# A change to a kernel

A Trainium2 kernel in raw Bass. Each change is traced through the code before it is run; then its result is given, and at the end why.

## The inputs

From the reference program:

~~~python
kernel_name = 'mk_early_fusion_embed_d1_tok_img768_r4_b86a06'
~~~

The reference program's inputs, by name, type and shape:

~~~text
x: float32 [8, 3, 112, 112]
x_txt: int32 [8, 512]
L0_tok_W_proj: float32 [192, 768]
L0_tok_b_proj: float32 [192]
L0_tok_gamma: float32 [192]
L0_tok_beta: float32 [192]
L0_txt_emb: float32 [8000, 192]
L0_txt_Wq: float32 [4, 192, 192]
L0_txt_bq: float32 [4, 192]
L0_txt_Wk: float32 [4, 192, 192]
L0_txt_bk: float32 [4, 192]
L0_txt_Wv: float32 [4, 192, 192]
L0_txt_bv: float32 [4, 192]
L0_txt_Wo: float32 [4, 192, 192]
L0_txt_bo: float32 [4, 192]
L0_txt_g1: float32 [4, 192]
L0_txt_bn1: float32 [4, 192]
L0_txt_W1: float32 [4, 192, 768]
L0_txt_bw1: float32 [4, 768]
L0_txt_W2: float32 [4, 768, 192]
L0_txt_bw2: float32 [4, 192]
L0_txt_g2: float32 [4, 192]
L0_txt_bn2: float32 [4, 192]
L0_attn_W_qkv: float32 [2304, 192]
L0_attn_scale: float32 [12]
L0_attn_W_out: float32 [192, 768]
L0_attn_b_out: float32 [192]
L0_ffn_gate_w: float32 [192, 8]
L0_ffn_w_up: float32 [8, 192, 768]
L0_ffn_b_up: float32 [8, 768]
L0_ffn_w_down: float32 [8, 768, 192]
L0_ffn_b_down: float32 [8, 192]
~~~

## The kernel

This version passes the check below. Parts that the changes do not touch are left out, as marked.

~~~python
import numpy as np
import concourse.bass as bass
from concourse import mybir
from contextlib import ExitStack
F32 = mybir.dt.float32
F32R = mybir.dt.float32r
BF16 = mybir.dt.bfloat16
I32 = mybir.dt.int32
U32 = mybir.dt.uint32
ALU = mybir.AluOpType
ACT = mybir.ActivationFunctionType
AX = mybir.AxisListType.X
B, IMG, TXT, D = 8, 49, 512, 192
N = IMG + TXT
P = 128
KC = 96
EPS = 1e-5
LAYERS, H1, DK = 4, 12, 16
FF = 768
H2, DH = 12, 64
EXPERTS = 8
VOCAB = 8000
BIG = 987654321.0
BASE = 16
# ... lines 25 to 29 left out
def embed_phase(nc, dram, tokens):
    TILES = B * TXT // P
# ... lines 32 to 34 left out
        sb = lambda n, s, d=F32: ctx.enter_context(nc.sbuf_tensor(n, s, d))
        sem = lambda n: ctx.enter_context(nc.semaphore(n))
        ids = sb("ids", [P, TILES], I32)
# ... lines 38 to 44 left out
        rows = sb("tok_rows", [P, 3, D])
# ... lines 46 to 54 left out
        ids_in, loaded, gathered, mm, dve, pool, stored = (
            sem(n) for n in ("ids_in", "tok_loaded", "gathered", "tok_mm", "tok_dve", "tok_pool", "tok_stored"))
        tick = sem("tok_tick")
        block = ctx.enter_context(nc.Block())
# ... lines 59 to 75 left out
        def _(g):
            g.wait_ge(dve, 4)
            for i in range(TILES):
                g.indirect_dma_start(words[:, i, :], None, dram["emb"],
                                     bass.IndirectOffsetOnAxis(ap=idu[:, i:i + 1], axis=0)).then_inc(gathered, 16)
            g.wait_ge(dve, 4 + 3 * IT)
            nc.gpsimd.memset(half[:, :], -0.5).then_inc(pool, 1)
            g.wait_ge(pool, 1)
            rsqrt_steps(nc, g, tick, rstd[0:98, :], mv[0:98, :, 1], var_eps[0:98, :], half[0:98, :], pool, 2)
            g.wait_ge(gathered, 16 * TILES)
            g.wait_ge(loaded, 64)
            for i in range(4):
                v = words[:, :, :].rearrange("p (b i) d -> p i b d", i=4)[:, i, :, :]
                nc.gpsimd.tensor_tensor(v, v, pos[:, i:i + 1, :].to_broadcast([P, B, D]), ALU.add).then_inc(pool, 1)
        @block.tensor
        def _(pe):
            pe.wait_ge(loaded, 64)
            for i in range(IT):
                for k in range(KT):
                    last = nc.tensor.matmul(ps[i][0:98, 0:D], patches[:, k, 98 * i:98 * i + 98], wproj[:, k, :],
                                            start=(k == 0), stop=(k == KT - 1))
                last.then_inc(mm, 1)
# ... lines 98 to 123 left out
RING = 3
def spread(main, side):
    out, done = [], 0
    for i, step in enumerate(main):
        out.append(step)
        due = len(side) * (i + 1) // len(main)
        out, done = out + side[done:due], due
    return out
class Counts:
    def __init__(self, steps, jobs, on_act, on_dve, start=None, first_job=0):
        self.steps, self.on_dve, self.first_job = steps, on_dve, first_job
        number = lambda kinds: {s: n for n, s in enumerate(x for x in steps if x[0] in kinds)}
        self.jobs = number(jobs)
# ... lines 137 to 142 left out
    def value(self, turn, name, step, turns_back=0):
        fixed = self.start[name] + self.tables[name][step] + 1 - turns_back * self.total(name)
        return turn * self.total(name) + fixed if self.looped else fixed
    looped = False
    def buffer(self, step):
        return (self.jobs[step] + self.first_job) % RING
    def freed(self, turn, step):
        j, order = self.jobs[step], list(self.jobs)
        if j < RING and not self.looped:
            return None
        before = order[j - RING]
        name = "dve" if before[0] in self.on_dve else "act"
        return name, self.value(turn, name, before, turns_back=1 if j < RING else 0)
class Region:
    def __init__(self, stage, past, steps, base, turn0, free, looped=False):
        self.stage, self.names, added = stage, stage.names, stage.added
        self.steps, self.turn0, self.looped, self.base, self.skip = steps, turn0, looped, base, len(past)
        every = self.every = past + steps
        self.where, self.sums = {}, {n: [0] for n in self.names}
        for i, step in enumerate(every):
# ... lines 163 to 165 left out
        free, used, opened, self.buffer, self.before = list(free), {}, {}, {}, {}
        self.free_at_start = None
        for i, step in enumerate(every):
# ... lines 169 to 185 left out
    def reached(self, it, name, i):
        fixed = self.base[name] + self.sums[name][i + 1] - self.sums[name][self.skip]
        return it * self.total(name) + fixed if self.looped else fixed
    def done(self, it, name, step, now):
        before = [i for i in self.where.get(step, []) if i < now + self.skip]
        return self.reached(it, name, before[-1]) if before else None
    def freed(self, it, now):
        i = self.before.get(now)
        if i is None:
            return None
        name = "dve" if self.every[i][0] in self.stage.on_dve else "act"
        return name, self.reached(it, name, i)
# ... lines 198 to 200 left out
ON_DVE = ("qk", "v", "max", "nt", "wo", "ft", "f2")
PARTS = {"v": 2, "wo": 2, "f1": 2, "f2": 4}
GROUP = 2
def half_steps(s, without=""):
# ... lines 205 to 215 left out
        step = next(left[k])
# ... lines 217 to 228 left out
    return step[0] not in PARTS or step[-1] == PARTS[step[0]] - 1
def first_part(step):
    return step[0] not in PARTS or step[-1] == 0
# ... lines 232 to 236 left out
def added(name, step):
    kind = step[0]
    if name == "pool":
        if kind == "split":
            return 4 if step[1] == "both" else 2
        return {"tx": 3, "wo": 2, "f2": 2, "res": 1, "ln": 3 if kind == "ln" and step[2] == 1 else 2}.get(kind, 0) * last_part(step)
    if name == "ln":
        return {"nt": 1, "wo": 8, "f2": 8, "ln": 4}.get(kind, 0) * last_part(step)
    return int(kind in {"mm": JOBS + ("pv",), "act": ON_ACT, "dve": ON_DVE}[name] and last_part(step))
class Encoder:
    names, on_dve = ("mm", "act", "dve", "ln", "pool"), ON_DVE
    added = staticmethod(added)
    @staticmethod
    def job(step):
        return None if step[0] not in JOBS else step[:-1] if step[0] in PARTS else step
    closes = staticmethod(last_part)
def encoder_phase(nc, dram, tokens):
# ... lines 254 to 264 left out
    with ExitStack() as ctx:
        sb = lambda n, s, d=F32: ctx.enter_context(nc.sbuf_tensor(n, s, d))
        sem = lambda n: ctx.enter_context(nc.semaphore(n))
        two = lambda n, s, d=F32: [sb(f"{n}{i}", s, d) for i in range(2)]
        ident = sb("ident", [P, P])
        raw = {"wqk": sb("wqk", [P, 2, 2 * D]), "w1": sb("w1", [P, 2, FF])}
        wqk, w1 = ([sb(f"{n}_{part}", raw[n].shape, F32R) for part in ("hi", "lo")] for n in ("wqk", "w1"))
# ... lines 272 to 277 left out
        rows = sb("enc_rows", [P, 6, D])
        h_in = two("h_in", [P, 4, D])
# ... lines 280 to 307 left out
        ring = [ctx.enter_context(nc.psum_tensor(f"ring{i}", [P, 2, 512], F32)) for i in range(RING)]
        acc = [ctx.enter_context(nc.psum_tensor(f"acc{i}", [P, 512], F32)) for i in range(2)]
        qk_dram = [nc.dram_tensor(f"qk_scratch{s}", [2, 2 * D, TXT], F32, kind="Internal").ap() for s in range(2)]
        fixed_in, mm, act, dve, ln, pool = (sem(n) for n in ("fixed_in", "mm", "act", "dve", "ln", "pool"))
# ... lines 312 to 314 left out
        h_loaded, res_in, spilled, max_in, stored = ([sem(f"{n}{s}") for s in range(2)] for n in
                                                     ("h_loaded", "res_in", "spilled", "max_in", "stored"))
        stacked = [[sem(f"stacked{s}_{g}") for g in range(3)] for s in range(2)]
        ones_set, tick = sem("ones_set"), sem("tick")
        h_dram = tokens[0:B * N, :].rearrange("(b n) d -> b n d", n=N)[:, IMG:N, :].rearrange(
            "b (i p) d -> b p i d", p=P)
        sems = {"mm": mm, "act": act, "dve": dve, "ln": ln, "pool": pool}
# ... lines 322 to 327 left out
        CHUNKS = ((P, slice(0, P)), (D - P, slice(P, D)))
        block = ctx.enter_context(nc.Block())
# ... lines 330 to 522 left out
                def link(ins):
                    at[0] += 1
                    ins.then_inc(ln, 1)
                    v.wait_ge(ln, ln_value())
# ... lines 527 to 719 left out
            def store(R, it, s, batch, now):
                await_step(sp, R, it, "pool", ("ln", s, 2), now)
                sp.sem_inc(tick, 1)
                sp.dma_start(h_dram[batch], h_out[:, :, :]).then_inc(stored[s], 16)
# ... lines 724 to 821 left out
TILES = [(i, min(P, N - P * i)) for i in range((N + P - 1) // P)]
# ... lines 823 to 829 left out
def batch_steps(without=""):
# ... lines 831 to 844 left out
    steps = [(k, next(left[k])) for k in A_ORDER]
    ahead = lambda x: x[0] in ("t", "ln") or x in (("lse", 0), ("maxt", 0)) or (
        x[0] in ("max", "sum") and x[1] < GH) or (x[0] == "qk" and x[2] < GH)
# ... lines 848 to 854 left out
class Attention:
    names, on_dve = ("mm", "act", "dve", "pool"), ("qk", "v", "maxt", "wo")
    on_pe = ("t", "qk", "v", "max", "maxt", "exp", "wo")
    @staticmethod
    def job(step):
        return ("max",) + step[1:] if step[0] == "sum" else step if step[0] in Attention.on_pe else None
    @staticmethod
    def closes(step):
        return step[0] != "max"
    @staticmethod
    def added(name, step):
        kind = step[0]
        if name == "pool":
            return int(kind == "exp" and step[1] % 2 == 1)
        if name == "act" and kind == "qk":
            return 2
        return int(kind in {"mm": Attention.on_pe + ("pv",), "act": ("t", "sum", "lse", "maxt", "exp"),
                            "dve": ("qk", "v", "max", "lse", "maxt", "take", "wo")}[name])
def flat(buf):
    return buf[:, :, :].rearrange("p a b -> p (a b)")[:, 512 - 2 * P:1024]
# ... lines 875 to 881 stand in the diff
    R_SECOND = Region(Attention, A_AHEAD + A_FIRST, A_BODY, R_FIRST.end(), 1, range(RING))
    R_LOOP = Region(Attention, A_BODY, A_BODY, R_SECOND.end(), 2, R_SECOND.free_at_start, looped=True)
# ... lines 884 to 888 left out
    with ExitStack() as ctx:
        sb = lambda n, s, d=F32: ctx.enter_context(nc.sbuf_tensor(n, s, d))
        sem = lambda n: ctx.enter_context(nc.semaphore("a_" + n))
        ident = sb("a_ident", [P, P])
# ... lines 893 to 901 left out
        xT = xT_and_shift[0:KC, :, :]
# ... lines 903 to 919 left out
        ring = [ctx.enter_context(nc.psum_tensor(f"a_ring{i}", [P, 2, 512], F32)) for i in range(RING)]
        acc = ctx.enter_context(nc.psum_tensor("a_acc", [P, 2, 512], F32))
        fixed_in, ready, loaded, loaded_again, mm, act, dve, ln, pool, stored = (sem(n) for n in (
# ... lines 923 to 929 stand in the diff
        def await_step(engine, R, it, name, step, now):
            value = R.done(it, name, step, now)
            if value is not None:
                engine.wait_ge(sems[name], value)
        def next_batch(R, h):
            return 1 if h < GH else 0
        block = ctx.enter_context(nc.Block())
        @block.sync
        def _(sp):
# ... lines 939 to 983 left out
            for dst, src in ((ident[:, :], dram["ident"]), (wqk[:, :, :], dram["a_wqk"]), (wv[:, :, :], dram["a_wv"]),
                             (wo[:, :, :], dram["a_wo"]), (b_out[:, :, :], dram["a_bout"].partition_broadcast(P)),
                             (scales[:, :], dram["a_scale"].partition_broadcast(P))):
                sp.dma_start(dst, src).then_inc(fixed_in, 16)
# ... lines 988 to 991 left out
            with sp.Fori(0, LOOPS) as it:
                steps(R_LOOP, it)
# ... lines 994 to 999 stand in the diff
                sp.wait_ge(placed[p], 48 * B)
        @block.gpsimd
# ... lines 1002 to 1126 left out
        def _(sc):
            def steps(R, it):
                for now, step in enumerate(R.steps):
# ... lines 1130 to 1157 left out
                    elif kind == "maxt":
                        g = step[1]
                        if g or R is not R_AHEAD:
                            sc.wait_ge(max_in[(g - 1) % GROUPS], per_batch(R, it, 32, 32))
                        nc.scalar.activation(shift_hi, flat(buf)[0:GH, 0:N], ACT.Copy).then_inc(act, 1)
                    elif kind == "exp":
                        h, i = step[1:]
                        r = TILES[i][1]
                        if h % 2 == 0:
# ... lines 1167 to 1172 stand in the diff
                steps(R, 0)
            with sc.Fori(0, LOOPS) as it:
# ... lines 1175 to 1261 left out
            for R in (R_FINAL, R_CLOSE):
                steps(R, 0)
# ... lines 1264 to 1273 stand in the diff
    assert turns * GT == T_ALL
    with ExitStack() as ctx:
        sb = lambda n, s, d=F32: ctx.enter_context(nc.sbuf_tensor(n, s, d))
# ... lines 1277 to 1283 stand in the diff
        logits = sb("r_logits", [P, GT, EXPERTS])
        stats = sb("r_stats", [P, GT, 6])
        mv = sb("r_mv", [P, GT, 2])
        rstd = sb("r_rstd", [P, GT])
        var_eps = sb("r_var_eps", [P, GT])
# ... lines 1289 to 1305 stand in the diff
                sp.dma_start(h[:, :, :], rows(fused, it)).then_inc(loaded, 16)
                sp.wait_ge(ln, it * (3 * GT) + (BASE + 3 * GT))
                sp.dma_start(rows(normed, it), xn[:, :, :]).then_inc(kept, 16)
# ... lines 1309 to 1315 stand in the diff
            with g.Fori(0, turns) as it:
                g.wait_ge(ln, it * (3 * GT) + (BASE + 2 * GT))
                rsqrt_steps(nc, g, tick, rstd[:, :], mv[:, :, 1], var_eps[:, :], half[:, :], rst, it * 2 + 1)
        @block.tensor
        def _(pe):
            pe.wait_ge(fixed_in, 32)
            with pe.Fori(0, turns) as it:
# ... lines 1323 to 1328 left out
                pe.wait_ge(xt_done, it + (BASE + 1))
                pe.wait_ge(lg_done, it + BASE)
                for i in range(GT):
                    for c in range(2):
                        last = nc.tensor.matmul(ps_g[:, EXPERTS * i:EXPERTS * i + EXPERTS], xT[:, c, P * i:P * i + P],
                                                gate_w[:, c, :], start=(c == 0), stop=(c == 1))
# ... lines 1335 to 1349 stand in the diff
                v.wait_ge(loaded, it * 16 + 16)
                for i in range(GT):
                    nc.vector.bn_stats(stats[:, i, :], h[:, i, :]).then_inc(ln, 1)
                v.wait_ge(ln, it * (3 * GT) + (BASE + GT))
# ... lines 1354 to 1356 left out
                v.wait_ge(rst, it * 2 + 2)
                v.wait_ge(kept, it * 32 + BASE)
                for i in range(GT):
                    nc.vector.tensor_scalar(xn[:, i, :], h[:, i, :], mv[:, i, 0:1], rstd[:, i:i + 1],
# ... lines 1361 to 1367 stand in the diff
        sem = lambda n: ctx.enter_context(nc.semaphore("p_" + n))
        logits = sb("p_logits", [P, T, E])
# ... lines 1370 to 1373 left out
        over = sb("p_over", [P, T, E, E])
# ... lines 1375 to 1378 left out
        before = sb("p_before", [P, P])
        ones = sb("p_ones", [P, P])
        run = [sb(f"p_run{k}", [P, T, E]) for k in range(2)]
        place = sb("p_place", [P, T, E])
        prod = [sb(f"p_prod{k}", [P, T, E]) for k in range(2)]
        slot_f = sb("p_slot_f", [P, 2, T])
        levels = sb("p_levels", [P, MOST])
        numbers = sb("p_numbers", [P, NBLOCKS])
        lane = sb("p_lane", [P, 1])
# ... lines 1388 to 1390 left out
        cum = sb("p_cum", [P, E, E])
        ends = sb("p_ends", [P, E])
# ... lines 1393 to 1404 stand in the diff
        def _(v):
            at = [0]
            def link(ins, name=None):
                at[0] += 1
                ins.then_inc(done, 1)
                v.wait_ge(done, at[0])
                if name:
                    progress[name] = at[0]
            tt = nc.vector.tensor_tensor
# ... lines 1414 to 1420 stand in the diff
            v.wait_ge(exp_done, 1)
# ... lines 1422 to 1424 left out
            for e in range(E):
                mine = lambda n: pr[:, :, e:e + 1].to_broadcast([P, T, n])
                if e:
                    ins = tt(over[:, :, e, 0:e], pr[:, :, 0:e], mine(e), ALU.is_ge)
# ... lines 1429 to 1432 left out
            for k in range(2):
                ins = nc.vector.tensor_scalar(is_k[k][:, :, :], rank[:, :, :], float(k), None, ALU.is_equal)
            link(ins)
            for k in range(2):
                ins = tt(is_k[k][:, :, :], is_k[k][:, :, :], per_tile(valid), ALU.mult)
            link(ins)
            link(tt(sel[:, :, :], is_k[0][:, :, :], is_k[1][:, :, :], ALU.add), "selected")
            for k in range(2):
# ... lines 1441 to 1447 stand in the diff
            a, d = 0, 1
# ... lines 1449 to 1463 left out
            for k in range(2):
                ins = tt(prod[k][:, :, :], is_k[k][:, :, :], place[:, :, :], ALU.mult)
            link(ins)
            for k in range(2):
                ins = nc.vector.tensor_reduce(slot_f[:, k, :], prod[k][:, :, :], AX, ALU.add)
            link(ins)
            link(nc.vector.tensor_copy(slot[:, :, :], slot_f[:, :, :]), "slots")
# ... lines 1471 to 1481 stand in the diff
            for dst, src in ((valid[:, :], dram["valid"]), (before[:, :], dram["before"]), (lane[:, :], dram["lane"]),
                             (levels[:, :], dram["levels"].partition_broadcast(P)),
# ... lines 1484 to 1493 stand in the diff
            nc.scalar.activation(ex[:, :, :], logits[:, :, :], ACT.Exp).then_inc(exp_done, 1)
        @block.tensor
        def _(pe):
            pe.wait_ge(fixed_in, 96)
            pe.wait_ge(done, progress["selected"])
            rhs = sel[:, :, :].rearrange("p t e -> p (t e)")
            nc.tensor.matmul(ps[0][:, 0:T * E], before[:, :], rhs, start=True, stop=True)
# ... lines 1501 to 1711 stand in the diff
    a = {k: np.asarray(v) for k, v in inputs.items()}
# ... lines 1713 to 1727 left out
    chunks = lambda w: w.reshape(w.shape[:-2] + (2, KC, w.shape[-1])).swapaxes(-3, -2)
# ... lines 1729 to 1758 left out
    arrays, dram = {}, {}
    for name, value in laid.items():
        arrays[f"in_{name}"] = con(value)
        dram[name] = nc.dram_tensor(f"in_{name}", value.shape, mybir.dt.from_np(value.dtype), kind="ExternalInput").ap()
# ... lines 1763 to 1766 left out
~~~

## The check

Each version is built for the chip and then run in the instruction-level simulator with its race detector on. The run must end, and the outputs must be finite and agree with the reference within bounds. A version can fail by a data race, a semaphore race, a deadlock, NaN or inf, wrong values, a read of memory that it has not written, or a refusal by the build. The simulator fills memory that was never written with NaN and refuses most reads of bytes that still belong to an earlier tile.

## Change 1, to the kernel above

~~~diff
--- before.py
+++ after.py
@@ -875,7 +875,7 @@
 def rows_of(t, b):
     v = t[0:t.shape[0] // N * N, :].rearrange("(b n) d -> b n d", n=N)
     return (v[:, 0:4 * P, :].rearrange("b (i p) d -> b p i d", p=P)[b], v[:, 4 * P:N, :][b])
-def attention_phase(nc, dram, tokens, fused):
+def attention_phase(nc, dram, tokens, fused, table):
     start = {n: BASE for n in Attention.names}
     R_AHEAD = Region(Attention, [], A_AHEAD, start, -1, range(RING))
     R_FIRST = Region(Attention, A_AHEAD, A_FIRST, R_AHEAD.end(), 0, range(RING))
@@ -923,7 +923,7 @@
             "fixed_in", "ready", "loaded", "loaded_again", "mm", "act", "dve", "ln", "pool", "stored"))
         placed = [sem(f"placed{p}") for p in range(PAIRS)]
         max_in = [sem(f"max_in{g}") for g in range(GROUPS)]
-        rst, pool_res, tick = sem("rst"), sem("pool_res"), sem("tick")
+        rst, pool_res, tick, made = sem("rst"), sem("pool_res"), sem("tick"), sem("made")
         sems = {"mm": mm, "act": act, "dve": dve, "pool": pool}
         def per_batch(R, it, each, more):
             return it * each + (R.turn0 * each + more)
@@ -994,6 +994,7 @@
             for R in (R_FINAL, R_CLOSE):
                 steps(R, 0)
             sp.wait_ge(stored, 32 * B + BASE)
+            sp.wait_ge(made, 16 * 7)
             for g in range(GROUPS):
                 sp.wait_ge(max_in[g], 32 * B)
             for p in range(PAIRS):
@@ -1167,6 +1168,14 @@
                             await_step(sc, R, it, "mm", ("pv", (h // 2 - 1) % PAIRS, i), now)
                         nc.scalar.activation(probs[i][0:r, h % 2, :], flat(buf)[0:r, 0:N], ACT.Exp).then_inc(act, 1)
             sc.sem_inc(act, BASE)
+            rows = table[:, :].rearrange("(e p) c -> p e c", p=P)
+            up = dram["wup_rows"].rearrange("(e k) (c f) -> c k e f", e=EXPERTS, c=2)
+            for dst, src in ((rows[0:KC, :, 0:FF], up[0]), (rows[KC:P, :, 0:FF], up[1, 0:P - KC]),
+                             (rows[0:D - P, :, FF:2 * FF], up[1, P - KC:KC]), (rows[D - P:P, :, FF:2 * FF], up[1, P - KC:KC]),
+                             (rows[:, :, WDOWN:BDOWN], dram["wdown_rows"].rearrange("(e p) c -> p e c", p=P)),
+                             (rows[:, :, BDOWN:BUP], dram["bdown"].partition_broadcast(P)),
+                             (rows[:, :, BUP:ROW], dram["bup_rows"].rearrange("(e p) c -> p e c", p=P))):
+                sc.dma_start(dst, src).then_inc(made, 16)
             sc.wait_ge(fixed_in, 96)
             sc.wait_ge(ready, 5)
             for R in (R_AHEAD, R_FIRST, R_SECOND):
@@ -1264,10 +1273,13 @@
 T_ALL = (B * N + P - 1) // P
 R_LAST = B * N - P * (T_ALL - 1)
 GT = 12
-BLOCK = 2 * P
+BLOCK = 4 * P
 NBLOCKS = (2 * B * N + EXPERTS * (BLOCK - 1)) // BLOCK
-PLACES = 4
-NBLOCKS += -NBLOCKS % PLACES
+XW = 208
+TABLES, XS = 3, 2
+LANES, CHUNKS = 102, 4
+WDOWN, BDOWN, BUP = 2 * FF, 2 * FF + 6 * D, 2 * FF + 7 * D
+ROW = BUP + 6
 MOST = (B * N + BLOCK - 1) // BLOCK
 def route_phase(nc, dram, fused, normed, logits_dram, slots_in):
     turns = T_ALL // GT
@@ -1277,7 +1289,8 @@
         sem = lambda n: ctx.enter_context(nc.semaphore("r_" + n))
         ident = sb("r_ident", [P, P])
         gate_w = sb("r_gate_w", [KC, 2, EXPERTS])
-        zeros = sb("r_zeros", [P, 1, D])
+        zeros = sb("r_zeros", [P, 4, XW])
+        lane = sb("r_lane", [P, 1])
         h = sb("r_h", [P, GT, D])
         xn = sb("r_xn", [P, GT, D])
         xT = sb("r_xT", [KC, 2, GT * P])
@@ -1289,17 +1302,18 @@
         half = sb("r_half", [P, GT])
         ps_t = ctx.enter_context(nc.psum_tensor("r_ps_t", [P, 2, GT * P], F32))
         ps_g = ctx.enter_context(nc.psum_tensor("r_ps_g", [P, 512], F32))
-        fixed_in, zeroed, padded, filled, loaded, ln, rst, mm_t, mm_g, xt_done, lg_done, kept, tick = (
-            sem(n) for n in ("fixed_in", "zeroed", "padded", "filled", "loaded", "ln", "rst", "mm_t", "mm_g", "xt", "lg",
+        fixed_in, lane_in, zeroed, padded, filled, loaded, ln, rst, mm_t, mm_g, xt_done, lg_done, kept, tick = (
+            sem(n) for n in ("fixed_in", "lane_in", "zeroed", "padded", "filled", "loaded", "ln", "rst", "mm_t", "mm_g", "xt", "lg",
                              "kept", "tick"))
-        rows = lambda t, k: t[:, :].rearrange("(g i p) d -> g p i d", p=P, i=GT)[k]
+        rows = lambda t, k: t[0:P * T_ALL, :].rearrange("(g i p) d -> g p i d", p=P, i=GT)[k]
         block = ctx.enter_context(nc.Block())
         @block.sync
         def _(sp):
             sp.dma_start(ident[:, :], dram["ident"]).then_inc(fixed_in, 16)
             sp.dma_start(gate_w[:, :, :], dram["gate_w"]).then_inc(fixed_in, 16)
+            sp.dma_start(lane[:, :], dram["lane"]).then_inc(lane_in, 16)
             sp.wait_ge(zeroed, 1)
-            sp.dma_start(fused[B * N:P * T_ALL, :], zeros[0:P - R_LAST, 0, :]).then_inc(padded, 16)
+            sp.dma_start(fused[B * N:P * T_ALL, :], zeros[0:P - R_LAST, 0, 0:D]).then_inc(padded, 16)
             sp.wait_ge(padded, 16)
             with sp.Fori(0, turns) as it:
                 sp.wait_ge(ln, it * (3 * GT) + BASE)
@@ -1309,7 +1323,7 @@
                 sp.wait_ge(lg_done, it + (BASE + 1))
                 sp.dma_start(rows(logits_dram, it), logits[:, :, :]).then_inc(kept, 16)
             sp.wait_ge(kept, 32 * turns + BASE)
-            sp.wait_ge(filled, 16)
+            sp.wait_ge(filled, 16 * NBLOCKS)
         @block.gpsimd
         def _(g):
             nc.gpsimd.memset(half[:, :], -0.5)
@@ -1335,15 +1349,18 @@
                 last.then_inc(mm_g, 1)
         @block.scalar
         def _(sc):
-            sc.wait_ge(zeroed, 1)
-            sc.dma_start(slots_in[:, :].rearrange("(p n) d -> p n d", p=P),
-                         zeros[:, :, :].to_broadcast([P, NBLOCKS * BLOCK // P, D])).then_inc(filled, 16)
+            sc.wait_ge(zeroed, 2)
+            for n in range(NBLOCKS):
+                sc.dma_start(slots_in[n * BLOCK:(n + 1) * BLOCK, :].rearrange("(p i) d -> p i d", i=4), zeros[:, :, :]).then_inc(filled, 16)
             with sc.Fori(0, turns) as it:
                 sc.wait_ge(mm_t, it + 1)
                 nc.scalar.activation(xT[:, :, :], ps_t[0:KC, :, :], ACT.Copy).then_inc(xt_done, 1)
         @block.vector
         def _(v):
             nc.vector.memset(zeros[:, :, :], 0.0).then_inc(zeroed, 1)
+            v.wait_ge(zeroed, 1)
+            v.wait_ge(lane_in, 16)
+            nc.vector.tensor_scalar(zeros[:, :, D], lane[:, :].to_broadcast([P, 4]), float(2 * B * N), None, ALU.add).then_inc(zeroed, 1)
             for s in (ln, xt_done, lg_done, kept):
                 v.sem_inc(s, BASE)
             with v.Fori(0, turns) as it:
@@ -1361,7 +1378,7 @@
                                             ALU.subtract, ALU.mult).then_inc(ln, 1)
                 v.wait_ge(mm_g, it + 1)
                 nc.vector.tensor_copy(logits[:, :, :].rearrange("p i e -> p (i e)"), ps_g[:, 0:GT * EXPERTS]).then_inc(lg_done, 1)
-def place_phase(nc, dram, logits_dram, normed, slots_in, expert_rows, weight, slot):
+def place_phase(nc, dram, logits_dram, normed, slots_in, which):
     E, T = EXPERTS, T_ALL
     with ExitStack() as ctx:
         sb = lambda n, s, d=F32: ctx.enter_context(nc.sbuf_tensor(n, s, d))
@@ -1393,12 +1410,12 @@
         base = sb("p_base", [P, E])
         past = sb("p_past", [P, NBLOCKS, E])
         owner = sb("p_owner", [P, NBLOCKS])
-        rows_f = sb("p_rows_f", [P, 3, NBLOCKS])
-        rows_i = sb("p_rows_i", [P, NBLOCKS, 3], U32)
-        xn = sb("p_xn", [P, T, D])
+        slot = sb("p_slot", [P, 2, T], U32)
+        token = sb("p_token", [P, T])
+        xn = [sb(f"p_xn{k}", [P, T, XW]) for k in range(2)]
         ps = [ctx.enter_context(nc.psum_tensor(f"p_ps{k}", [P, 512], F32)) for k in range(2)]
-        fixed_in, lg_in, xn_in, done, exp_done, mm, kept, scattered = (
-            sem(n) for n in ("fixed_in", "lg_in", "xn_in", "done", "exp", "mm", "kept", "scattered"))
+        fixed_in, lg_in, xn_in, done, exp_done, mm, scattered = (
+            sem(n) for n in ("fixed_in", "lg_in", "xn_in", "done", "exp", "mm", "scattered"))
         block = ctx.enter_context(nc.Block())
         progress = {}
         @block.vector
@@ -1414,7 +1431,12 @@
             per_tile = lambda t: t[:, :].rearrange("p (i a) -> p i a", a=1).to_broadcast([P, T, E])
             nc.vector.memset(ones[:, :], 1.0)
             nc.vector.memset(over[:, :, :, :], 0.0)
+            for k in range(2):
+                ins = nc.vector.memset(xn[k][:, :, D + 2:XW], 0.0)
+            link(ins)
             v.wait_ge(fixed_in, 96)
+            link(nc.vector.tensor_scalar(token[:, 0:NBLOCKS], numbers[:, :], float(P), lane[:, 0:1], ALU.mult, ALU.add))
+            link(nc.vector.tensor_scalar(token[:, NBLOCKS:T], token[:, 0:T - NBLOCKS], float(P * NBLOCKS), None, ALU.add))
             v.wait_ge(lg_in, 16)
             link(nc.vector.tensor_reduce(top[:, :], logits[:, :, :], AX, ALU.max))
             link(tt(logits[:, :, :], logits[:, :, :], per_tile(top), ALU.subtract), "shifted")
@@ -1441,7 +1463,8 @@
                 ins = tt(prod[k][:, :, :], is_k[k][:, :, :], pr[:, :, :], ALU.mult)
             link(ins)
             for k in range(2):
-                ins = nc.vector.tensor_reduce(weight[:, k, :], prod[k][:, :, :], AX, ALU.add)
+                nc.vector.tensor_scalar(xn[k][:, :, D], token[:, :], 2.0, float(k), ALU.mult, ALU.add)
+                ins = nc.vector.tensor_reduce(xn[k][:, :, D + 1], prod[k][:, :, :], AX, ALU.add)
             link(ins)
             v.wait_ge(mm, 1)
             link(nc.vector.tensor_copy(run[0][:, :, :].rearrange("p t e -> p (t e)"), ps[1][:, 0:T * E]))
@@ -1471,11 +1494,8 @@
             link(tt(past[:, :, :], ends[:, :].rearrange("p (a e) -> p a e", a=1).to_broadcast([P, NBLOCKS, E]),
                     numbers[:, :].rearrange("p (n a) -> p n a", a=1).to_broadcast([P, NBLOCKS, E]), ALU.is_le))
             link(nc.vector.tensor_reduce(owner[:, :], past[:, :, :], AX, ALU.add))
-            link(nc.vector.tensor_scalar(rows_f[:, 2, :], owner[:, :], float(E - 1), None, ALU.min))
-            for k, per in enumerate((KC, P)):
-                ins = nc.vector.tensor_scalar(rows_f[:, k, :], rows_f[:, 2, :], float(per), lane[:, 0:1], ALU.mult, ALU.add)
-            link(ins)
-            link(nc.vector.tensor_copy(rows_i[:, :, :].rearrange("p n k -> p k n"), rows_f[:, :, :]), "rows")
+            link(nc.vector.tensor_scalar(owner[:, :], owner[:, :], float(E - 1), float(P), ALU.min, ALU.mult))
+            link(nc.vector.tensor_scalar(which[:, :], owner[:, :], lane[:, 0:1], None, ALU.add))
         @block.sync
         def _(sp):
             sp.dma_start(logits[:, :, :], logits_dram[:, :].rearrange("(t p) e -> p t e", p=P)).then_inc(lg_in, 16)
@@ -1484,10 +1504,8 @@
                              (numbers[:, :], dram["numbers"].partition_broadcast(P)),
                              (upto[:, :, :], dram["upto"].partition_broadcast(P))):
                 sp.dma_start(dst, src).then_inc(fixed_in, 16)
-            sp.dma_start(xn[:, :, :], normed[:, :].rearrange("(t p) d -> p t d", p=P)).then_inc(xn_in, 16)
-            sp.wait_ge(done, progress["rows"])
-            sp.dma_start(expert_rows[:, :].rearrange("(n p) k -> p n k", p=P), rows_i[:, :, :]).then_inc(kept, 16)
-            sp.wait_ge(kept, 16)
+            for k in range(2):
+                sp.dma_start(xn[k][:, :, 0:D], normed[:, :].rearrange("(t p) d -> p t d", p=P)).then_inc(xn_in, 16)
         @block.scalar
         def _(sc):
             sc.wait_ge(done, progress["shifted"])
@@ -1501,211 +1519,201 @@
             nc.tensor.matmul(ps[1][:, 0:T * E], ones[:, :], rhs, start=True, stop=True).then_inc(mm, 1)
         @block.gpsimd
         def _(g):
-            g.wait_ge(xn_in, 16)
+            g.wait_ge(xn_in, 32)
             g.wait_ge(done, progress["slots"])
             for i in range(T):
                 r = P if i < T - 1 else R_LAST
                 for k in range(2):
                     g.indirect_dma_start(slots_in, bass.IndirectOffsetOnAxis(ap=slot[0:r, k, i:i + 1], axis=0),
-                                         xn[0:r, i, :], None).then_inc(scattered, 16)
+                                         xn[k][0:r, i, :], None).then_inc(scattered, 16)
             g.wait_ge(scattered, 32 * T)
-def block_steps():
-    out = [("t", 0)]
-    for b in range(PLACES):
-        out += [("up", b, m) for m in range(4)]
-        out += [("t", b + 1)] if b + 1 < PLACES else []
-        out += [("up", b, 4), ("up", b, 5)]
-        out += [("down", b, 0), ("down", b, 1)]
-    return out
-def blocks_phase(nc, dram, slots_in, slots_out, expert_rows):
-    C = Counts(block_steps(), ("t", "up", "down"), ("up",), ("t", "down"))
-    C.looped = True
-    assert len(C.jobs) % RING == 0 and NBLOCKS % PLACES == 0
-    turns = NBLOCKS // PLACES
+BUFFERS = 8
+def blocks_steps():
+    ahead = lambda n: [("hi", n, 0), ("hi", n, 1), ("lo", n, 0), ("lo", n, 1), ("t", n, 0), ("t", n, 1)]
+    out = ahead(0)
+    for n in range(NBLOCKS):
+        turn = [("up", n, 0), ("hi", n + 1, 0), ("up", n, 1), ("down", n - 1, 0), ("t", n + 1, 0), ("up", n, 2), ("hi", n + 1, 1),
+                ("lo", n + 1, 0), ("t", n + 1, 1), ("up", n, 3), ("down", n - 1, 1), ("lo", n + 1, 1), ("up", n, 4), ("up", n, 5)]
+        out += [x for x in turn if 0 <= x[1] < NBLOCKS]
+    return out + [("down", NBLOCKS - 1, 0), ("down", NBLOCKS - 1, 1)]
+class Blocks:
+    names, on_dve = ("mm", "act", "dve"), ("t", "down")
+    @staticmethod
+    def job(step):
+        return step if step[0] in ("t", "up", "down") else None
+    @staticmethod
+    def closes(step):
+        return True
+    @staticmethod
+    def added(name, step):
+        return {"mm": {"t": 1, "up": 1, "down": 1}, "act": {"up": 1, "hi": 1}, "dve": {"t": 2, "down": 2, "lo": 1}}[name].get(step[0], 0)
+def blocks_phase(nc, dram, table_dram, slots_in, fused, shares, which, out_dram):
+    R = Region(Blocks, [], blocks_steps(), {n: 0 for n in Blocks.names}, 0, range(BUFFERS))
+    LAST = len(R.steps)
+    reached = lambda name, step: R.done(0, name, step, LAST)
     with ExitStack() as ctx:
         sb = lambda n, s, d=F32: ctx.enter_context(nc.sbuf_tensor(n, s, d))
-        each = lambda n, s, d=F32: [sb(f"m_{n}{b}", s, d) for b in range(PLACES)]
+        each = lambda k, n, s, d=F32: [sb(f"m_{n}{b}", s, d) for b in range(k)]
         sem = lambda n: ctx.enter_context(nc.semaphore("m_" + n))
+        LOW = D - P
         ident = sb("m_ident", [P, P])
-        which = each("which", [P, 3], U32)
-        wup = each("wup", [KC, 2, FF])
-        wdown = each("wdown", [P, 6, D])
-        bup = each("bup", [P, 6])
-        bdown = each("bdown", [P, D])
-        x = each("x", [P, 2, D])
-        xT = each("xT", [KC, 2, BLOCK])
-        hid = each("hid", [P, 6, BLOCK])
-        y = each("y", [P, 2, D])
-        ring = [ctx.enter_context(nc.psum_tensor(f"m_ring{i}", [P, 2, 512], F32)) for i in range(RING)]
-        fixed_in, mm, act, dve, tick = (sem(n) for n in ("fixed_in", "mm", "act", "dve", "tick"))
-        which_in, gathered, x_in, stored = ([sem(f"{n}{b}") for b in range(PLACES)] for n in ("which_in", "gathered", "x_in", "stored"))
-        sems = {"mm": mm, "act": act, "dve": dve}
+        table = each(TABLES, "table", [P, ROW])
+        w_hi = each(2, "wup_hi", [P, 2, FF], F32R)
+        w_lo = each(2, "wup_lo", [P, 2, FF], F32R)
+        x = each(XS, "x", [P, 4, XW])
+        ids = sb("m_ids", [P, NBLOCKS, 4], U32)
+        part = sb("m_part", [P, NBLOCKS, 4])
+        x_hi = each(2, "x_hi", [P, 2, BLOCK], F32R)
+        x_lo = each(2, "x_lo", [P, BLOCK], F32R)
+        hid = each(2, "hid", [P, 6, BLOCK])
+        y = each(2, "y", [P, 4, D])
+        EACH = B * N // (LANES * CHUNKS)
+        h = sb("m_h", [LANES, CHUNKS, EACH, D])
+        got = sb("m_got", [LANES, CHUNKS, EACH, 2, D])
+        ring = [ctx.enter_context(nc.psum_tensor(f"m_ring{i}", [P, 512], F32)) for i in range(BUFFERS)]
+        fixed_in, mm, act, dve, h_in, added, stored = (
+            sem(n) for n in ("fixed_in", "mm", "act", "dve", "h_in", "added", "stored"))
+        scattered = [sem(f"scattered{k}") for k in range(2)]
+        got_in = [sem(f"got_in{c}") for c in range(CHUNKS)]
+        gathered, x_in = [sem(f"gathered{b}") for b in range(TABLES)], [sem(f"x_in{b}") for b in range(XS)]
+        sems = {"act": act, "dve": dve}
         block = ctx.enter_context(nc.Block())
-        of_block = lambda t, n: t[:, :].rearrange("(n i p) d -> n p i d", p=P, i=2)[n]
         @block.sync
         def _(sp):
             sp.dma_start(ident[:, :], dram["ident"]).then_inc(fixed_in, 16)
-            with sp.Fori(0, turns) as it:
-                for b in range(PLACES):
-                    sp.wait_ge(dve, C.value(it, "dve", ("down", b, 1), turns_back=1))
-                    sp.sem_inc(tick, 1)
-                    sp.dma_start(which[b][:, :], expert_rows[:, :].rearrange("(n p) k -> n p k", p=P)[it * PLACES + b]).then_inc(which_in[b], 16)
-                    sp.dma_start(x[b][:, :, :], of_block(slots_in, it * PLACES + b)).then_inc(x_in[b], 16)
+            for n in range(NBLOCKS):
+                if n >= XS:
+                    sp.wait_ge(dve, reached("dve", ("t", n - XS, 1)))
+                rows = slots_in[n * BLOCK:(n + 1) * BLOCK, :].rearrange("(p i) d -> p i d", i=4)
+                sp.dma_start(x[n % XS][:, :, :], rows).then_inc(x_in[n % XS], 16)
+            sp.dma_start(h[:, :, :, :], fused[0:B * N, :].rearrange("(p c i) d -> p c i d", p=LANES, c=CHUNKS)).then_inc(h_in, 16)
+            for s in (0, 1):
+                sp.wait_ge(scattered[s], 64 * ((NBLOCKS + 1 - s) // 2))
+            pairs = shares[0:2 * B * N, :].rearrange("(p c i k) d -> c p i k d", p=LANES, c=CHUNKS, k=2)
+            for c in range(CHUNKS):
+                sp.dma_start(got[:, c, :, :, :], pairs[c]).then_inc(got_in[c], 16)
+            for c in range(CHUNKS):
+                sp.wait_ge(added, 2 * c + 2)
+                sp.dma_start(out_dram.rearrange("(p c i) d -> c p i d", p=LANES, c=CHUNKS)[c], h[:, c, :, :]).then_inc(stored, 16)
+            sp.wait_ge(stored, 16 * CHUNKS)
         @block.gpsimd
         def _(g):
-            with g.Fori(0, turns) as it:
-                for b in range(PLACES):
-                    g.wait_ge(which_in[b], it * 16 + 16)
-                    g.wait_ge(dve, C.value(it, "dve", ("down", b, 1), turns_back=1))
-                    g.sem_inc(tick, 1)
-                    for dst, table, k, r in ((wup[b][:, :, :].rearrange("p c f -> p (c f)"), "wup_rows", 0, KC),
-                                             (wdown[b][:, :, :].rearrange("p k d -> p (k d)"), "wdown_rows", 1, P),
-                                             (bup[b][:, :], "bup_rows", 1, P), (bdown[b][:, :], "bdown", 2, P)):
-                        g.indirect_dma_start(dst, None, dram[table],
-                                             bass.IndirectOffsetOnAxis(ap=which[b][0:r, k:k + 1], axis=0)).then_inc(gathered[b], 16)
+            def gather(n):
+                g.indirect_dma_start(table[n % TABLES][:, :], None, table_dram,
+                                     bass.IndirectOffsetOnAxis(ap=which[:, n:n + 1], axis=0)).then_inc(gathered[n % TABLES], 16)
+            for n in range(TABLES):
+                gather(n)
+            for n in range(NBLOCKS):
+                for j in range(2):
+                    g.wait_ge(dve, reached("dve", ("down", n, j)))
+                    for i in (2 * j, 2 * j + 1):
+                        g.indirect_dma_start(shares, bass.IndirectOffsetOnAxis(ap=ids[:, n, i:i + 1], axis=0),
+                                             y[n % 2][:, i, :], None).then_inc(scattered[n % 2], 16)
+                if n + TABLES < NBLOCKS:
+                    gather(n + TABLES)
+            for s in (0, 1):
+                g.wait_ge(scattered[s], 64 * ((NBLOCKS + 1 - s) // 2))
         @block.tensor
         def _(pe):
             pe.wait_ge(fixed_in, 16)
-            with pe.Fori(0, turns) as it:
-                for step in C.steps:
-                    kind, b = step[0], step[1]
-                    buf = ring[C.buffer(step)]
-                    name, value = C.freed(it, step)
-                    pe.wait_ge(sems[name], value)
-                    if kind == "t":
-                        pe.wait_ge(x_in[b], it * 16 + 16)
-                        for c in range(2):
-                            for i in range(2):
-                                last = nc.tensor.transpose(buf[0:KC, 0, BLOCK * c + P * i:BLOCK * c + P * i + P],
-                                                           x[b][:, i, KC * c:KC * c + KC], ident[:, :])
-                    elif kind == "up":
-                        m = step[2]
-                        if m == 0:
-                            pe.wait_ge(gathered[b], it * 64 + 64)
-                            pe.wait_ge(dve, C.value(it, "dve", ("t", b)))
-                        for c in range(2):
-                            last = nc.tensor.matmul(buf[:, 0, 0:BLOCK], wup[b][:, c, P * m:P * m + P], xT[b][:, c, :],
-                                                    start=(c == 0), stop=(c == 1))
-                    else:
-                        i = step[2]
-                        if i == 0:
-                            pe.wait_ge(act, C.value(it, "act", ("up", b, 5)))
+            for now, step in enumerate(R.steps):
+                kind, n, m = step
+                if kind not in ("t", "up", "down"):
+                    continue
+                buf = ring[R.buffer[now]]
+                freed = R.freed(0, now)
+                if freed:
+                    pe.wait_ge(sems[freed[0]], freed[1])
+                if kind == "t":
+                    pe.wait_ge(x_in[n % XS], 16 * (n // XS) + 16)
+                    k, cols = ((P, slice(0, P)), (LOW, slice(P, D)))[m]
+                    for i in range(4):
+                        last = nc.tensor.transpose(buf[0:k, P * i:P * i + P], x[n % XS][:, i, cols], ident[:, :])
+                elif kind == "up":
+                    if m == 0:
+                        pe.wait_ge(act, reached("act", ("hi", n, 1)))
+                        pe.wait_ge(dve, max(reached("dve", ("lo", n, 1)), reached("dve", ("t", n, 1))))
+                    f, hi, lo, xh, xl = slice(P * m, P * m + P), w_hi[n % 2], w_lo[n % 2], x_hi[n % 2], x_lo[n % 2]
+                    for i, (w, v) in enumerate(((hi[:, 0, f], xh[:, 0, :]), (hi[:, 0, f], xl[:, :]), (lo[:, 0, f], xh[:, 0, :]),
+                                                (hi[:, 1, f], xh[:, 1, :]), (lo[0:LOW, 1, f], xh[0:LOW, 1, :]))):
+                        last = nc.tensor.matmul(buf[:, 0:BLOCK], w, v, start=(i == 0), stop=(i == 4))
+                else:
+                    if m == 0:
+                        pe.wait_ge(act, reached("act", ("up", n, 5)))
+                    for i in (2 * m, 2 * m + 1):
                         for k in range(6):
-                            last = nc.tensor.matmul(buf[:, 0, 0:D], hid[b][:, k, P * i:P * i + P], wdown[b][:, k, :],
+                            last = nc.tensor.matmul(buf[:, D * (i % 2):D * (i % 2) + D], hid[n % 2][:, k, P * i:P * i + P],
+                                                    table[n % TABLES][:, WDOWN + D * k:WDOWN + D * k + D],
                                                     start=(k == 0), stop=(k == 5))
-                    last.then_inc(mm, 1)
+                last.then_inc(mm, 1)
         @block.scalar
         def _(sc):
-            def store(it, b):
-                sc.wait_ge(dve, C.value(it, "dve", ("down", b, 1)))
-                sc.sem_inc(tick, 1)
-                sc.dma_start(of_block(slots_out, it * PLACES + b), y[b][:, :, :]).then_inc(stored[b], 16)
-            sc.sem_inc(act, BASE)
-            with sc.Fori(0, turns) as it:
-                for step in C.steps:
-                    kind, b = step[0], step[1]
-                    if kind != "up":
-                        continue
-                    buf = ring[C.buffer(step)]
-                    sc.wait_ge(mm, C.value(it, "mm", step))
-                    m = step[2]
+            for now, step in enumerate(R.steps):
+                kind, n, m = step
+                if kind == "hi":
                     if m == 0:
-                        sc.wait_ge(gathered[b], it * 64 + 64)
-                    nc.scalar.activation(hid[b][:, m, :], buf[:, 0, 0:BLOCK], ACT.Gelu, bias=bup[b][:, m:m + 1]).then_inc(act, 1)
-                    if m == 5 and b:
-                        store(it, b - 1)
-                store(it, PLACES - 1)
-            for b in range(PLACES):
-                sc.wait_ge(stored[b], turns * 16 + BASE)
+                        sc.wait_ge(gathered[n % TABLES], 16 * (n // TABLES) + 16)
+                    nc.scalar.activation(w_hi[n % 2][:, m, :], table[n % TABLES][:, FF * m:FF * m + FF], ACT.Copy).then_inc(act, 1)
+                elif kind == "up":
+                    sc.wait_ge(mm, reached("mm", step))
+                    nc.scalar.activation(hid[n % 2][:, m, :], ring[R.buffer[now]][:, 0:BLOCK], ACT.Gelu,
+                                         bias=table[n % TABLES][:, BUP + m:BUP + m + 1]).then_inc(act, 1)
         @block.vector
         def _(v):
-            for s in (mm, dve, *stored):
-                v.sem_inc(s, BASE)
-            with v.Fori(0, turns) as it:
-                for step in C.steps:
-                    if step[0] == "up":
-                        continue
-                    b, buf = step[1], ring[C.buffer(step)]
-                    if step[0] == "t":
-                        v.wait_ge(mm, C.value(it, "mm", step))
-                        nc.vector.tensor_copy(xT[b][:, :, :].rearrange("p c n -> p (c n)"), buf[0:KC, 0, :]).then_inc(dve, 1)
-                        continue
-                    i = step[2]
-                    if i == 0:
-                        v.wait_ge(stored[b], it * 16 + BASE)
-                        v.wait_ge(gathered[b], it * 64 + 64)
-                    v.wait_ge(mm, C.value(it, "mm", step))
-                    nc.vector.tensor_tensor(y[b][:, i, :], buf[:, 0, 0:D], bdown[b][:, :], ALU.add).then_inc(dve, 1)
-def combine_phase(nc, fused, slots_out, weight, slot, out_dram):
-    T, CH = T_ALL, 6
-    chunks = T // CH
-    with ExitStack() as ctx:
-        sb = lambda n, s, d=F32: ctx.enter_context(nc.sbuf_tensor(n, s, d))
-        sem = lambda n: ctx.enter_context(nc.semaphore("c_" + n))
-        h = sb("c_h", [P, T, D])
-        got = [sb(f"c_got{k}", [P, T, D]) for k in range(2)]
-        h_in, set_up, done, stored = (sem(n) for n in ("h_in", "set_up", "done", "stored"))
-        gathered = [sem(f"gathered{c}") for c in range(chunks)]
-        rows = lambda t, c: t[0:P * (T - 1), :].rearrange("(t p) d -> p t d", p=P)[:, CH * c:min(CH * c + CH, T - 1), :]
-        block = ctx.enter_context(nc.Block())
-        @block.gpsimd
-        def _(g):
-            g.wait_ge(set_up, 1)
-            for i in range(T):
-                r = P if i < T - 1 else R_LAST
+            for now, step in enumerate(R.steps):
+                kind, n, m = step
+                if kind == "lo":
+                    v.wait_ge(act, reached("act", ("hi", n, m)))
+                    r = (P, LOW)[m]
+                    nc.vector.tensor_tensor(w_lo[n % 2][0:r, m, :], table[n % TABLES][0:r, FF * m:FF * m + FF],
+                                            w_hi[n % 2][0:r, m, :].bitcast(F32), ALU.subtract).then_inc(dve, 1)
+                elif kind == "t":
+                    buf, xh = ring[R.buffer[now]], x_hi[n % 2]
+                    v.wait_ge(mm, reached("mm", step))
+                    r = (P, LOW)[m]
+                    if m == 0:
+                        nc.vector.tensor_copy(ids[:, n, :], x[n % XS][:, :, D])
+                        nc.vector.tensor_copy(part[:, n, :], x[n % XS][:, :, D + 1])
+                    nc.vector.tensor_copy(xh[0:r, m, :], buf[0:r, 0:BLOCK]).then_inc(dve, 1)
+                    v.wait_ge(dve, reached("dve", step) - 1)
+                    low = x_lo[n % 2][:, :] if m == 0 else xh[LOW:P, 1, :]
+                    nc.vector.tensor_tensor(low, buf[0:r, 0:BLOCK], xh[0:r, m, :].bitcast(F32), ALU.subtract).then_inc(dve, 1)
+                elif kind == "down":
+                    if m == 0 and n >= 2:
+                        v.wait_ge(scattered[n % 2], 64 * (n // 2))
+                    v.wait_ge(mm, reached("mm", step))
+                    out = y[n % 2][:, 2 * m:2 * m + 2, :]
+                    bias = table[n % TABLES][:, BDOWN:BDOWN + D].rearrange("p (i d) -> p i d", i=1).to_broadcast([P, 2, D])
+                    nc.vector.tensor_tensor(out, ring[R.buffer[now]][:, 0:2 * D].rearrange("p (i d) -> p i d", i=2), bias,
+                                            ALU.add).then_inc(dve, 1)
+                    v.wait_ge(dve, reached("dve", step) - 1)
+                    share = part[:, n, 2 * m:2 * m + 2].rearrange("p (i a) -> p i a", a=1).to_broadcast([P, 2, D])
+                    nc.vector.tensor_tensor(out, out, share, ALU.mult).then_inc(dve, 1)
+            v.wait_ge(h_in, 16)
+            for c in range(CHUNKS):
+                v.wait_ge(got_in[c], 16)
                 for k in range(2):
-                    g.indirect_dma_start(got[k][0:r, i, :], None, slots_out,
-                                         bass.IndirectOffsetOnAxis(ap=slot[0:r, k, i:i + 1], axis=0)).then_inc(gathered[i // CH], 16)
-        @block.vector
-        def _(v):
-            for k in range(2):
-                ins = nc.vector.memset(got[k][:, T - 1, :], 0.0)
-            ins.then_inc(set_up, 1)
-            v.wait_ge(h_in, 16)
-            at = 0
-            for c in range(chunks):
-                v.wait_ge(gathered[c], 32 * CH)
-                t = slice(CH * c, CH * c + CH)
-                for k in range(2):
-                    w = weight[:, k, t].rearrange("p (i a) -> p i a", a=1).to_broadcast([P, CH, D])
-                    ins = nc.vector.tensor_tensor(got[k][:, t, :], got[k][:, t, :], w, ALU.mult)
-                ins.then_inc(done, 1)
-                for k in range(2):
-                    at += 1
-                    v.wait_ge(done, at)
-                    nc.vector.tensor_tensor(h[:, t, :], h[:, t, :], got[k][:, t, :], ALU.add).then_inc(done, 1)
-                at += 1
-                v.wait_ge(done, at)
-        @block.sync
-        def _(sp):
-            sp.dma_start(h[:, :, :], fused[:, :].rearrange("(t p) d -> p t d", p=P)).then_inc(h_in, 16)
-            for c in range(chunks):
-                sp.wait_ge(done, 3 * c + 3)
-                last = min(CH * c + CH, T - 1)
-                sp.dma_start(rows(out_dram, c), h[:, CH * c:last, :]).then_inc(stored, 16)
-            sp.dma_start(out_dram[P * (T - 1):B * N, :], h[0:R_LAST, T - 1, :]).then_inc(stored, 16)
-            sp.wait_ge(stored, 16 * (chunks + 1))
-def experts_phase(nc, dram, fused, out_dram):
+                    nc.vector.tensor_tensor(h[:, c, :, :], h[:, c, :, :], got[:, c, :, k, :], ALU.add).then_inc(added, 1)
+                    v.wait_ge(added, 2 * c + k + 1)
+def experts_phase(nc, dram, fused, table, out_dram):
     internal = lambda n, s, d=F32: nc.dram_tensor(n, s, d, kind="Internal").ap()
     normed = internal("normed", [P * T_ALL, D])
     logits = internal("gate_logits", [P * T_ALL, EXPERTS])
-    slots_in = internal("slots_in", [NBLOCKS * BLOCK, D])
-    slots_out = internal("slots_out", [NBLOCKS * BLOCK, D])
-    expert_rows = internal("expert_rows", [NBLOCKS * P, 3], U32)
+    slots_in = internal("slots_in", [NBLOCKS * BLOCK, XW])
+    shares = internal("shares", [2 * B * N + P, D])
     with ExitStack() as ctx:
-        weight = ctx.enter_context(nc.sbuf_tensor("weight", [P, 2, T_ALL], F32))
-        slot = ctx.enter_context(nc.sbuf_tensor("slot", [P, 2, T_ALL], U32))
+        which = ctx.enter_context(nc.sbuf_tensor("which", [P, NBLOCKS], U32))
         route_phase(nc, dram, fused, normed, logits, slots_in)
-        place_phase(nc, dram, logits, normed, slots_in, expert_rows, weight, slot)
-        blocks_phase(nc, dram, slots_in, slots_out, expert_rows)
-        combine_phase(nc, fused, slots_out, weight, slot, out_dram)
+        place_phase(nc, dram, logits, normed, slots_in, which)
+        blocks_phase(nc, dram, table, slots_in, fused, shares, which, out_dram)
 def build(nc, dram, out):
     tokens = nc.dram_tensor("tokens", [(B + 1) * N, D], F32, kind="Internal").ap()
     fused = nc.dram_tensor("fused", [P * T_ALL, D], F32, kind="Internal").ap()
+    table = nc.dram_tensor("expert_table", [EXPERTS * P, ROW], F32, kind="Internal").ap()
     embed_phase(nc, dram, tokens)
     encoder_phase(nc, dram, tokens)
-    attention_phase(nc, dram, tokens, fused)
-    experts_phase(nc, dram, fused, out.rearrange("b n d -> (b n) d"))
+    attention_phase(nc, dram, tokens, fused, table)
+    experts_phase(nc, dram, fused, table, out.rearrange("b n d -> (b n) d"))
 def kernel(**inputs):
     import concourse.bacc as _bacc
     from concourse.bass_utils import run_bass_kernel_spmd as _run
~~~

### Trace

1. Hunks in order.
   - `attention_phase` gains `table`, a semaphore `made`, seven ACT-queue DRAM copies and one wait on SP.
   - Constants: `BLOCK` is 512; `XW`, `TABLES`, `XS`, `LANES`, `CHUNKS` and the row offsets are new.
   - `route_phase`: `zeros` becomes [P,4,208] with a lane id in column D; `slots_in` is filled by `NBLOCKS` DMAs.
   - `place_phase`: ids and weights go into two `xn` buffers of 208 columns; `which` replaces `expert_rows`.
   - `blocks_phase` is rewritten: `Region`, eight PSUM banks, F32R split, scatter into `shares`, final add. `combine_phase` is removed.

2. Constants. B·N = 4488, T_ALL = 36, R_LAST = 8. NBLOCKS = (8976 + 4088)//512 = 25, which bounds the sum of the eight rounded-up counts. 102·4·11 = 4488, so `EACH` = 11. `MOST` = 9.

3. Expert table. `up[0]` is [96, 8, 768] and fills rows 0–95 of columns 0–767; `up[1, 0:32]` fills rows 96–127. `up[1, 32:96]` goes to rows 0–63 and again to 64–127 of the second half. Down weights fill 1536–2687, `bdown` 2688–2879, `bup` 2880–2885, and ROW = 2886. Every column is written. `made` gets 7·16 = 112, and `sp.wait_ge(made, 16 * 7)` waits for all of it before the phase closes. The Trainium skill's page on DMA says the full increment means the data landed.

4. Route. SP reads `zeros[0:P - R_LAST, 0, 0:D]` after `zeroed` 1 while DVE may be writing column 192. Do these meet? SP reads bytes 0–767 of the row; DVE writes bytes 768, 1600, 2432, 3264. They are disjoint. ACT fills after `sc.wait_ge(zeroed, 2)`. `sp.wait_ge(filled, 16 * NBLOCKS)` is 400 for 25 DMAs, covering 12800 rows.

5. Place. `token[:, 0:NBLOCKS]` = 128·numbers + lane, then columns 25–35 come from columns 0–10 plus 3200. This gives 128·t + p if `numbers` holds 0..24; its host line is left out, and it is compared with `ends`, whose lines are also left out. `xn` columns: 0–191 by DMA, 192 and 193 by DVE, 194–207 by memset. The writes are disjoint and in place before `progress["slots"]`, and `g.wait_ge(xn_in, 32)` covers both loads. `progress["rows"]` has no remaining printed user. `which` is min(owner, 7)·128 + lane, a row of the 1024-row table.

6. SBUF in blocks, bytes per partition: table 34632, w_hi 12288, w_lo 12288, x 6656, ids and part 800, x_hi 8192, x_lo 4096, hid 24576, y 6144, h 33792, got 67584, ident 512, which 100. The sum is 211660. The skill's SBUF page gives about 208 KiB usable, leaving about 1,200. Rounding each tensor to 32 bytes adds under 200. It fits, narrowly. PSUM is 8·2 KiB = 16 KiB, exactly full.

7. Up product. Chunk 0 contributes hi·xh, hi·xl, lo·xh. In chunk 1, weight rows 64–127 repeat rows 0–63 and `xh[LOW:P, 1, :]` holds the low half of x, so one K=128 matmul gives hi·xh + hi·xl; `lo[0:LOW, 1, f]` adds lo·xh. Unwritten `w_lo` rows 64–127 of chunk 1 are never read. DVE reads one PSUM and one SBUF operand there, which is legal.

8. Semaphore counts. Start 0: act after `ahead(0)` is 2; dve after lo, lo, t, t is 6. PE `up(0,0)` waits act 2 and dve 6. Inside t, `reached - 1` is the copy's own increment, 3 for t(0,0). Turn 0: ACT up(0,0) gives act 3, hi(1,0) gives 4. Each semaphore is incremented by one compute engine in step order. Some `Region` lines are left out, so only the printed `reached` and `freed` are relied on.

9. Double buffers, middle trip n = 4 (turn 4).
   - hi(5,0) rewrites `w_hi[1]`, last read by up(3,*). ACT has already waited for mm of up(3,5), and those matmuls waited on lo(3,1).
   - lo(5,0) rewrites `w_lo[1]` after act hi(5,0), so it is ordered too.
   - t(5,0) rewrites `x_hi[1]` after its mm count; PE completes matmuls in order, so up(3,*) is done.
   - up(4,0) rewrites `hid[0]`, read by down(2,1) in turn 3. ACT has waited for up(3,5), which follows it.
   - x: SP waits dve t(n-2,1), after the transposes and after DVE's id and weight copies.

10. Table slots. `gather(n + TABLES)` follows the wait on down(n,1). That step follows act up(n,5), lo(n) and the bias reads, so slot n%3 is free. `gathered` waits are 16, 16, 16, 32 for n = 0..3; only one gather per semaphore is in flight. PE and DVE readers are behind ACT through act or mm.

11. y and scatter. down(2,0) waits `scattered[0]` ≥ 64, exactly the four DMAs of n = 0; n = 24 waits 768, from twelve earlier blocks. Final counts are 64·13 and 64·12. No circular wait arises: gather n+1 depends on down(n-2,1), in turn n-1, before hi(n+1,0) in turn n.

12. Two down groups share one bank. The second group's start clears bits, not data, and the first group is complete, so columns 0–191 stay. One bank's reader is DVE after the final mm.

13. Destinations of unused slots. Slot row 4p+i carries id 8976+p, weight 0. Within one DMA ids are unique. Do different DMAs collide? Yes: for an empty partition, i = 0..3 all write row 8976+p, and the four scatters have no wait on `scattered` between them. At most 8976 of 12800 slots are used, so this occurs. The skill says DMAs on one queue are not ordered in their writes. The values do not matter, since `shares[0:2 * B * N, :]` excludes those rows, and 9103 is the last of 9104 rows. Whether the detector resolves indirect destinations by row is not shown by any printed line; this access stays open.

14. Combine. Real ids 2·token+k cover all of rows 0–8975. SP waits for both `scattered` totals before reading `pairs`. `added` is 2c+k+1 and SP stores at 2c+2. The chunk view ((p·4+c)·11+i)·2+k matches the `h` view.

15. Weighing. Values, counts, buffer reuse and space close as far as the printed lines show. The riskiest access is the overlapping write of dummy rows in step 13: no line orders it, but `pairs` never reads it, and no result depends on its order. The tight SBUF total and the unseen `numbers` and `Region` lines are lesser risks. A pass is the likelier result; a data race on the dummy rows is the main alternative.

Verdict before the run: it passes the check (chance of passing: 66 in 100).

### Result

The version failed with a data race.

~~~text
RaceCondition: Single-core race (core 0)
WRITE(shares) without proper synchronization with prior op WRITE(shares) that updates m_scattered1 to 16, but this WRITE only waited on m_scattered1 >= 0. Both are SDMA packets (numbered per (queue, engine) ring, over the whole run, in the order their producers registered them): prior is packet #112 on SWDGE queue 0 (qPoolDynamic) engine 8; current is packet #113 on SWDGE queue 0 (qPoolDynamic) engine 8: same ring (engine 8), but no packet from #112 up to (not including) #113 carries DMB or WB, and a bit on the later packet itself orders nothing before it. Remedy: DMB or WB on the earlier pack [cut]
Prior Instruction I-15680 :  PL DMACopy out=[dt.float32@shares_set:[[192, 9104], [1, 192]]] in=[dt.float32@m_y1_set:[[768, 128], [1, 192]], dt.uint32@m_ids_set+4:[[100, 128], [1, 1]], R[Pool_last_index_15678]] queue=qPoolDynamic mode=Copy oob_is_err=True cce_op=AluOpType.bypass single_packet=False ant_dge_precooked=False  update:S[m_scattered1]+=16
Current Instruction I-15683 :  PL DMACopy out=[dt.float32@shares_set:[[192, 9104], [1, 192]]] in=[dt.float32@m_y1_set+192:[[768, 128], [1, 192]], dt.uint32@m_ids_set+5:[[100, 128], [1, 1]], R[Pool_last_index_15681]] queue=qPoolDynamic mode=Copy oob_is_err=True cce_op=AluOpType.bypass single_packet=False ant_dge_precooked=False  update:S[m_scattered1]+=16
~~~

## Trying a fix

Step 13 names the fault: `m_ids_set+4` and `+5` are columns i = 0 and 1 of block 1, whose dummy rows coincide in `shares`. The second write's 0 against the first's 16 on `m_scattered1` shows no ordering. The message is cut at its remedy. Neighbouring blocks share those rows too.

~~~diff
--- before.py
+++ after.py
@@ -1290,5 +1290,5 @@
         ident = sb("r_ident", [P, P])
         gate_w = sb("r_gate_w", [KC, 2, EXPERTS])
-        zeros = sb("r_zeros", [P, 4, XW])
+        zeros = sb("r_zeros", [P, 8, XW])
         lane = sb("r_lane", [P, 1])
         h = sb("r_h", [P, GT, D])
@@ -1352,5 +1352,6 @@
             sc.wait_ge(zeroed, 2)
             for n in range(NBLOCKS):
-                sc.dma_start(slots_in[n * BLOCK:(n + 1) * BLOCK, :].rearrange("(p i) d -> p i d", i=4), zeros[:, :, :]).then_inc(filled, 16)
+                s = 4 * (n % 2)
+                sc.dma_start(slots_in[n * BLOCK:(n + 1) * BLOCK, :].rearrange("(p i) d -> p i d", i=4), zeros[:, s:s + 4, :]).then_inc(filled, 16)
             with sc.Fori(0, turns) as it:
                 sc.wait_ge(mm_t, it + 1)
@@ -1361,5 +1362,7 @@
             v.wait_ge(zeroed, 1)
             v.wait_ge(lane_in, 16)
-            nc.vector.tensor_scalar(zeros[:, :, D], lane[:, :].to_broadcast([P, 4]), float(2 * B * N), None, ALU.add).then_inc(zeroed, 1)
+            for i in range(8):
+                ins = nc.vector.tensor_scalar(zeros[:, i, D:D + 1], lane[:, :], float(2 * B * N + P * i), None, ALU.add)
+            ins.then_inc(zeroed, 1)
             for s in (ln, xt_done, lg_done, kept):
                 v.sem_inc(s, BASE)
@@ -1701,5 +1704,5 @@
     logits = internal("gate_logits", [P * T_ALL, EXPERTS])
     slots_in = internal("slots_in", [NBLOCKS * BLOCK, XW])
-    shares = internal("shares", [2 * B * N + P, D])
+    shares = internal("shares", [2 * B * N + 2 * BLOCK, D])
     with ExitStack() as ctx:
         which = ctx.enter_context(nc.sbuf_tensor("which", [P, NBLOCKS], U32))
~~~

Dummy ids become 8976 + 128·(4·(n%2) + i) + p, so the scatters of one block and of neighbouring blocks never meet. Blocks n and n + 2 reuse rows, but DVE's wait on `scattered[n % 2]` before `down` and Pool's wait on `dve` order them. The largest id is 9999 of 10000 rows. `zeros` grows by 3328 bytes in the route phase only. Later faults or wrong values through `numbers`, hidden so far, remain the risk. Chance of passing: 84 in 100.

The patched version passed the check.

The pass confirms that the clash over dummy rows was the only fault the check met; the patched version was not run on a chip. The patch cures it with distinct destinations and adds no wait, so the scatters of neighbouring blocks may still overlap. It costs 896 more rows of `shares` and 3328 more bytes per partition of `zeros`. The parity split between neighbouring blocks was not tested apart from the rest.

## Why change 1 failed

The Trainium skill's DMA page gives the rule: two DMAs on one engine and queue are not ordered in their writes, and the ordering that a kernel author has is a wait on the earlier DMA's full completion count before the later one is issued. The message also names a barrier on the earlier packet, DMB or WB, which this packet does not carry. Before the change, each block stored its result to its own rows of `slots_out`, so padding rows never met.

A chip's outputs would not be harmed: the clashing rows hold products with share 0, and `pairs` reads only `shares[0:2 * B * N, :]`. Only the checker objects.

The trace in hindsight. Step 13 reached the exact rows, then left the access open because no printed line shows whether the detector resolves indirect destinations by row. Both step 13 ("do not matter") and step 15 discounted it because `pairs` never reads those rows. That weighed the outputs, whereas the check fails a version for a data race by itself. Unread bytes do not excuse two unordered writes. The printed loop `for i in (2 * j, 2 * j + 1)` issues two scatters with no wait between them, and the id formula gives both the same row where both slots of a partition are unused. That was enough to forecast a data race.

Step 13 also did not follow the ids from block to block. Fill ids repeat in every block, and the wait in step 11, `v.wait_ge(scattered[n % 2], 64 * (n // 2))`, covers block n-2 and not n-1. So a clash between neighbouring blocks stood too; it was not run separately. The patched version closes it by giving even and odd blocks separate rows, and relies on that same wait where blocks of one parity reuse them. The SBUF total in step 6, 211660 bytes, recounts correctly.

To carry over. When rows are scattered by indirect DMA, padding rows included, work out their destination ids across all DMAs in flight. A repeated row whose writers nothing orders is a data race to this check even if nobody reads it.
